# Causal masking and row maximum of the scores moved from mask matmuls plus a reduce on PE and DVE to a fused add-and-max on DVE

A Trainium2 kernel in raw Bass, reviewed for correctness before it was run.

## The reference

~~~python
import numpy as np
import jax
import jax.numpy as jnp
def _softmax(x, axis=-1):
    return jax.nn.softmax(x, axis=axis)
def _gelu(x):
    return jax.nn.gelu(x, approximate=True)
def _silu(x):
    return jax.nn.silu(x)
def _sigmoid(x):
    return jax.nn.sigmoid(x)
def _layernorm(x, axis=-1, eps=1e-05):
    m = jnp.mean(x, axis=axis, keepdims=True)
    v = jnp.var(x, axis=axis, keepdims=True)
    return (x - m) / jnp.sqrt(v + eps)
def _scatter_add(tgt, idx, src, axis=0):
    return tgt.at[idx].add(src)
def _segment_sum(src, seg, n):
    return jax.ops.segment_sum(src, seg, n)
kernel_name = 'mk_seq_postln_d1_jaxref_r8_642313'
def setup_inputs(seed: int=0):
    np.random.seed(seed)
    _w = jnp.asarray
    def _L0_attn_setup():
        import jax, jax.numpy as jnp
        import numpy as np
        D_MODEL = 128
        NUM_HEADS = 16
        HEAD_DIM = D_MODEL // NUM_HEADS
        ALPHA = 1.0
        key = jax.random.key(seed)
        ks = jax.random.split(key, 9)
        B, T, D = (2, 256, D_MODEL)
        s = 1.0 / np.sqrt(D)
        inp = {'x': jax.random.normal(ks[0], (B, T, D), dtype=jnp.float32), 'Wq': jax.random.uniform(ks[1], (D, D), jnp.float32, -s, s), 'bq': jax.random.uniform(ks[2], (D,), jnp.float32, -s, s), 'Wk': jax.random.uniform(ks[3], (D, D), jnp.float32, -s, s), 'bk': jax.random.uniform(ks[4], (D,), jnp.float32, -s, s), 'Wv': jax.random.uniform(ks[5], (D, D), jnp.float32, -s, s), 'bv': jax.random.uniform(ks[6], (D,), jnp.float32, -s, s), 'Wo': jax.random.uniform(ks[7], (D, D), jnp.float32, -s, s), 'bo': jax.random.uniform(ks[8], (D,), jnp.float32, -s, s)}
        return inp
    _L0_attn_in = _L0_attn_setup()
    def _L0_ffn_setup():
        import jax, jax.numpy as jnp
        import numpy as np
        D_IN, D_HID = (128, 512)
        def _ternary(key, shape):
            return jax.random.randint(key, shape, -1, 2).astype(jnp.float32)
        def _tlin(x, w, s):
            return jnp.einsum('bsi,oi->bso', x, w) * s
        key = jax.random.key(seed)
        ks = jax.random.split(key, 12)
        inv = lambda fan: 1.0 / np.sqrt(fan).astype(np.float32)
        return {'x': jax.random.normal(ks[0], (4, 256, D_IN), dtype=jnp.float32), 'w1_w': _ternary(ks[1], (D_HID, D_IN)), 'w1_s': jax.random.uniform(ks[2], (D_HID,), dtype=jnp.float32) * inv(D_IN), 'w2_w': _ternary(ks[3], (D_HID, D_IN)), 'w2_s': jax.random.uniform(ks[4], (D_HID,), dtype=jnp.float32) * inv(D_IN), 'h1_w': _ternary(ks[5], (D_HID, D_HID)), 'h1_s': jax.random.uniform(ks[6], (D_HID,), dtype=jnp.float32) * inv(D_HID), 'h2_w': _ternary(ks[7], (D_HID, D_HID)), 'h2_s': jax.random.uniform(ks[8], (D_HID,), dtype=jnp.float32) * inv(D_HID), 'w3_w': _ternary(ks[9], (D_IN, D_HID)), 'w3_s': jax.random.uniform(ks[10], (D_IN,), dtype=jnp.float32) * inv(D_HID)}
    _L0_ffn_in = _L0_ffn_setup()
    _d = {'L0_attn_x': _L0_attn_in['x'], 'L0_attn_Wq': _L0_attn_in['Wq'], 'L0_attn_bq': _L0_attn_in['bq'], 'L0_attn_Wk': _L0_attn_in['Wk'], 'L0_attn_bk': _L0_attn_in['bk'], 'L0_attn_Wv': _L0_attn_in['Wv'], 'L0_attn_bv': _L0_attn_in['bv'], 'L0_attn_Wo': _L0_attn_in['Wo'], 'L0_attn_bo': _L0_attn_in['bo'], 'L0_ffn_w1_w': _L0_ffn_in['w1_w'], 'L0_ffn_w1_s': _L0_ffn_in['w1_s'], 'L0_ffn_w2_w': _L0_ffn_in['w2_w'], 'L0_ffn_w2_s': _L0_ffn_in['w2_s'], 'L0_ffn_h1_w': _L0_ffn_in['h1_w'], 'L0_ffn_h1_s': _L0_ffn_in['h1_s'], 'L0_ffn_h2_w': _L0_ffn_in['h2_w'], 'L0_ffn_h2_s': _L0_ffn_in['h2_s'], 'L0_ffn_w3_w': _L0_ffn_in['w3_w'], 'L0_ffn_w3_s': _L0_ffn_in['w3_s']}
    _x0 = _d['L0_attn_x']
    _d['L0_attn_x'] = jax.random.normal(jax.random.fold_in(jax.random.key(seed), 1), (32, 256, 128), dtype=_x0.dtype)
    del _x0
    return _d
def reference(L0_attn_x, L0_attn_Wq, L0_attn_bq, L0_attn_Wk, L0_attn_bk, L0_attn_Wv, L0_attn_bv, L0_attn_Wo, L0_attn_bo, L0_ffn_w1_w, L0_ffn_w1_s, L0_ffn_w2_w, L0_ffn_w2_s, L0_ffn_h1_w, L0_ffn_h1_s, L0_ffn_h2_w, L0_ffn_h2_s, L0_ffn_w3_w, L0_ffn_w3_s):
    def _L0_attn_ref(x, Wq, bq, Wk, bk, Wv, bv, Wo, bo):
        import jax, jax.numpy as jnp
        import numpy as np
        D_MODEL = 128
        NUM_HEADS = 16
        HEAD_DIM = D_MODEL // NUM_HEADS
        ALPHA = 1.0
        B, T, D = x.shape
        H, hd = (NUM_HEADS, HEAD_DIM)
        def split_heads(y):
            return y.reshape(B, T, H, hd).transpose(0, 2, 1, 3)
        Q = split_heads(x @ Wq.T + bq)
        K = split_heads(x @ Wk.T + bk)
        V = split_heads(x @ Wv.T + bv)
        scores = jnp.einsum('bhid,bhjd->bhij', Q, K) / jnp.sqrt(jnp.float32(hd))
        t = jnp.arange(T)
        delta = t[:, None] - t[None, :]
        causal_mask = delta < 0
        decay = jnp.where(causal_mask, 0.0, -delta.astype(jnp.float32) ** ALPHA)
        scores = jnp.where(causal_mask, -jnp.inf, scores) + decay
        attn = jax.nn.softmax(scores, axis=-1)
        out = jnp.einsum('bhij,bhjd->bhid', attn, V)
        out = out.transpose(0, 2, 1, 3).reshape(B, T, D)
        return out @ Wo.T + bo
    def _L0_ffn_ref(x, w1_w, w1_s, w2_w, w2_s, h1_w, h1_s, h2_w, h2_s, w3_w, w3_s):
        import jax, jax.numpy as jnp
        import numpy as np
        D_IN, D_HID = (128, 512)
        def _ternary(key, shape):
            return jax.random.randint(key, shape, -1, 2).astype(jnp.float32)
        def _tlin(x, w, s):
            return jnp.einsum('bsi,oi->bso', x, w) * s
        h = jax.nn.silu(_tlin(x, w1_w, w1_s)) * _tlin(x, w2_w, w2_s)
        h = jax.nn.gelu(_tlin(h, h1_w, h1_s), approximate=False)
        h = jax.nn.gelu(_tlin(h, h2_w, h2_s), approximate=False)
        return _tlin(h, w3_w, w3_s)
    x = L0_attn_x
    x = _layernorm(x + _L0_attn_ref(x, L0_attn_Wq, L0_attn_bq, L0_attn_Wk, L0_attn_bk, L0_attn_Wv, L0_attn_bv, L0_attn_Wo, L0_attn_bo), axis=-1)
    x = _layernorm(x + _L0_ffn_ref(x, L0_ffn_w1_w, L0_ffn_w1_s, L0_ffn_w2_w, L0_ffn_w2_s, L0_ffn_h1_w, L0_ffn_h1_s, L0_ffn_h2_w, L0_ffn_h2_s, L0_ffn_w3_w, L0_ffn_w3_s), axis=-1)
    return x
_drawn_inputs = setup_inputs
def setup_inputs(seed=0):
    import zlib
    import numpy as np
    out = dict(_drawn_inputs(seed))
    spreads = {}
    factors = {'L0_attn_bq': 8.0,
     'L0_attn_bk': 8.0,
     'L0_ffn_w1_w': 8.0,
     'L0_ffn_w1_s': 8.0,
     'L0_ffn_w2_w': 8.0,
     'L0_ffn_w2_s': 8.0,
     'L0_ffn_h1_w': 8.0,
     'L0_ffn_h1_s': 8.0,
     'L0_ffn_h2_w': 8.0,
     'L0_ffn_h2_s': 8.0,
     'L0_ffn_w3_w': 8.0,
     'L0_ffn_w3_s': 8.0}
    for name, (base, spread) in spreads.items():
        noise = np.random.default_rng([zlib.crc32(name.encode()), seed]).standard_normal(out[name].shape)
        drawn = base * np.exp(spread * noise) if base else spread * noise
        out[name] = jnp.asarray(drawn.astype(out[name].dtype))
    for name, factor in factors.items():
        out[name] = (out[name] * factor).astype(out[name].dtype)
    return out
~~~

## The kernel before

This version passed the check below.

Parts that the change does not touch are left out, as marked.

~~~python
from contextlib import ExitStack
import numpy as np
import concourse.bass as bass
from concourse import mybir
F32 = mybir.dt.float32
F32R = mybir.dt.float32r
BF16 = mybir.dt.bfloat16
I32 = mybir.dt.int32
ALU = mybir.AluOpType
ACT = mybir.ActivationFunctionType
AX_X = mybir.AxisListType.X
P = 128
B, T, D = 32, 256, 128
H, HD = 16, 8
FF = 512
KT = FF // P
PAIRS = B // 2
TOK = 2 * T
TT = TOK // P
U, C = 4, 4
BIG = -(2.0 ** 100)
EPS = 1e-5
ROW_DATA, ROW_MAX, ROWS = 4, 28, 30
Q_PARTS, K_PARTS = "hlh", "hhl"
AFTER_S = {
    0: [("gu", 0), ("pv", 1, 3)], 1: [("gu", 1), ("araw", 1), ("ghi", 0)], 2: [("gu", 2), ("atr", 1), ("anorm", 1), ("ghi", 1)],
    3: [("gu", 3), ("ghi", 2)], 4: [("atT", 1), ("ghi", 3), ("table", "gelu")],
    5: [("wo",), ("h", 1, 0)], 6: [("h", 1, 1), ("qx",)], 7: [("h", 1, 2), ("qq",)],
    8: [("h", 1, 3)], 9: [("mT", 0), ("qhi",), ("qstack",)], 10: [("h", 2, 0), ("zt", 1), ("lnstat", 1), ("rstd", 1)],
    11: [("h", 2, 1)], 12: [("lnnorm", 1), ("h", 2, 2)], 13: [("h", 2, 3)], 14: [("qk",), ("table", "exp")],
}
AFTER_ST = {
    0: [("w3",)], 1: [("mT", 1), ("res2",)], 2: [("khi",), ("kstack",), ("qv",)], 4: [("zt", 2), ("lnstat", 2)], 5: [("rstd", 2)],
    6: [("x1t",)], 7: [("lnnorm", 2)], 8: [("xload",), ("x1split",)], 11: [("araw", 0)], 13: [("atr", 0), ("anorm", 0)],
    15: [("atT", 0), ("table", "silu")],
}
HP = H // 2
def make_schedule():
    steps = []
    for n in range(2 * HP):
        steps.append(("s", n // HP, n % HP))
        if n % HP == HP - 1:
            steps.append(("max", n // HP))
        steps += AFTER_S.get(n, [])
    for n in range(2 * HP):
# ... lines 46 to 55 left out
SCHEDULE = make_schedule()
STAGE_L = [("pv", 1, 3), ("araw", 1), ("atr", 1), ("anorm", 1), ("atT", 1),
           ("wo",), ("zt", 1), ("lnstat", 1), ("rstd", 1), ("lnnorm", 1), ("x1t",), ("x1split",)]
PAIR_OF_STAGE = {"Q": 1, "A": 0, "L": -1, "F": -2, "X": 2, "T": 0}
# ... lines 60 to 67 left out
F_UNITS = [(n, m) for m in range(KT) for n in ("g", "u")] + [
    ("h", i, m) for i in (1, 2) for m in range(KT)] + [("w3",), ("zt", 2)]
F_BY_ACT = [u for u in F_UNITS if u[0] in "gh"]
ONE_KINDS = ("qx", "qq", "qk", "qv", "mT", "atr", "atT", "wo", "zt", "x1t")
TABLES = [s for s in SCHEDULE if s[0] == "table"]
ONE_UNITS = [s for s in SCHEDULE if s[0] in ONE_KINDS and s != ("zt", 2)]
def build_layer(nc, x, wq, wk, wv, wo, vecs, bv, w1, w2, h1, h2, w3, qrows, krows, out):
    ctx = ExitStack()
    with ctx:
        def sb(name, shape, dt=F32):
            return ctx.enter_context(nc.sbuf_tensor(name, shape, dt))
        def sem(name):
            return ctx.enter_context(nc.semaphore(name))
        class Signal:
            def __init__(self, name, per, unit=1):
                self.sem, self.per, self.unit = sem(name), per, unit
            def wait(self, eng, pair, k=None):
                v = (pair * self.per + (self.per if k is None else k)) * self.unit
                if isinstance(v, int) and v <= 0:
                    return
                eng.wait_ge(self.sem, v)
        wq_sb, wk_sb = sb("wq_sb", [P, D]), sb("wk_sb", [P, D])
        wv_sb, wo_sb = sb("wv_sb", [P, D]), sb("wo_sb", [P, D])
        vec_sb = sb("vec_sb", [P, 4 + 4 * KT])
        bq_scaled = sb("bq_scaled", [P, 1])
        bv_sb = sb("bv_sb", [P, D])
        ident = sb("ident", [P, P])
        ident_bf = sb("ident_bf", [P, P], BF16)
        mask2 = sb("mask2", [P, 2, P], BF16)
        neg_half = sb("neg_half", [P, TT])
        ones_col = sb("ones_col", [P, 1])
        SPLIT = (("w1", FF), ("w2", FF), ("h1", KT * FF), ("h2", KT * FF), ("w3", KT * D))
        w_hi = {n: sb(n + "_hi", [P, c], F32R) for n, c in SPLIT}
        w_lo = {n: sb(n + "_lo", [P, c], F32R) for n, c in SPLIT}
        lo_max = sb("lo_max", [P, sum(c for _, c in SPLIT) // FF])
        lo_all = sb("lo_all", [P, 1])
        lo_flag = sb("lo_flag", [1, 1])
        table_in, table_out = sb("table_in", [1, 1]), sb("table_out", [1, 1])
        x_tok = sb("x_tok", [P, TT, D])
        xT = [sb(f"xT{i}", [P, TOK]) for i in range(2)]
        qk32 = [sb("q32", [P, TOK]), sb("k32", [P, TOK])]
        qk_hi = [sb("q_hi", [P, TOK], F32R), sb("k_hi", [P, TOK], F32R)]
        qk_lo = [sb("q_lo", [P, TOK], F32R), sb("k_lo", [P, TOK], F32R)]
        qs = [sb(f"qs{i}", [P, U, TOK], F32R) for i in range(2)]
        ks = [sb(f"ks{i}", [P, U, TOK], F32R) for i in range(2)]
        vst = [sb(f"vst{i}", [P, TT, U, C, 32]) for i in range(2)]
        mx3 = sb("mx3", [P, C, U, 3])
        m32 = sb("m32", [P, 2, C, U])
        mhl = sb("mhl", [P, 2, C, 2, U])
        mT_sb = sb("mT_sb", [32, T], F32R)
        pt = [sb(f"pt{i}", [P, C, 3 * P]) for i in range(U)]
        raw = sb("raw", [P, TOK])
        rT = sb("rT", [P, 4, P])
        rec = sb("rec", [P, 4, C, 2])
        attn = sb("attn", [P, 2, D])
        attT = sb("attT", [P, TOK])
        zT = [sb(f"zT{i}", [P, TOK]) for i in (1, 2)]
        st6 = [sb(f"st6_{i}", [P, TT, 6]) for i in (1, 2)]
        mv = [sb(f"mv{i}", [P, TT, 2]) for i in (1, 2)]
        ve = [sb(f"ve{i}", [P, TT]) for i in (1, 2)]
        rstd = [sb(f"rstd{i}", [P, TT]) for i in (1, 2)]
        x1 = sb("x1", [P, TT, D])
        x1T = [sb(f"x1T{i}", [P, TOK]) for i in range(2)]
        x1hi, x1lo = sb("x1hi", [P, TOK], F32R), sb("x1lo", [P, TOK], F32R)
        sg = sb("sg", [P, 2, TOK])
        hf = sb("hf", [P, 4, TOK])
        h_hi = [sb(f"hhi{i}", [P, KT, TOK], F32R) for i in range(2)]
        h_lo = [sb(f"hlo{i}", [P, KT, TOK], F32R) for i in range(2)]
        o_tok = sb("o_tok", [P, TT, D])
        ps = ctx.enter_context(nc.psum_tensor("ps", [P, 8, TOK], F32))
        SCORE, FB, PVB, ONE = ((0, 1), (2, 3)), (4, 5), 6, 7
        LN_BANK = (ONE, FB[1])
        proj_in = sem("proj_in")
        rows_in = sem("rows_in")
        ffn_in = sem("ffn_in")
        bq_ready = sem("bq_ready")
        pool_const, vst_zero = sem("pool_const"), sem("vst_zero")
        rows_done = sem("rows_done")
        split_hi, split_lo, split_mx = sem("split_hi"), sem("split_lo"), sem("split_mx")
        lo_summed, lo_product, flag_ready = sem("lo_summed"), sem("lo_product"), sem("flag_ready")
        x_loaded = Signal("x_loaded", 1, 16)
        q_full = Signal("q_full", 4)
        xT_ready = Signal("xT_ready", 1)
        qk32_ready = Signal("qk32_ready", 2)
        qkhi_ready = Signal("qkhi_ready", 2)
        qklo_ready = Signal("qklo_ready", 2)
        v_ready = Signal("v_ready", 2)
        stacked = Signal("stacked", 24, 16)
        s_full = Signal("s_full", 2 * HP)
        s_free = Signal("s_free", 2 * HP)
        m_step = Signal("m_step", 8)
        mT_full = Signal("mT_full", 2)
        mT_ready = Signal("mT_ready", 2)
        m_sent = Signal("m_sent", 8, 16)
        t_full = Signal("t_full", 2 * HP)
        t_free = Signal("t_free", 2 * HP)
        masked = Signal("masked", 2 * HP)
        pv_done = Signal("pv_done", 8)
        raw_ready = Signal("raw_ready", 2)
        at_full = Signal("at_full", 4)
        rT_ready = Signal("rT_ready", 2)
        rec_ready = Signal("rec_ready", 2)
        attn_ready = Signal("attn_ready", 8)
        attT_ready = Signal("attT_ready", 2)
        l_full = Signal("l_full", 3)
        e_full = Signal("e_full", 2)
        f_full = Signal("f_full", 4 * KT)
        f_act = Signal("f_act", len(F_BY_ACT))
        f_dve = Signal("f_dve", KT)
        zT_ready = [Signal(f"zT{i}_ready", 1) for i in (1, 2)]
        ln_stats = [Signal(f"ln{i}_stats", TT) for i in (1, 2)]
# ... lines 179 to 202 left out
        def wait_score_banks(eng, n, pair):
            if n < 2:
                t_free.wait(eng, pair - 1, n - 2 + 2 * HP + 1)
            elif n < 2 * HP + 2:
                s_free.wait(eng, pair, n - 1)
            else:
                t_free.wait(eng, pair, n - 2 * HP - 1)
# ... lines 210 to 243 left out
        spare = [hf[:, m, :] for m in range(4)] + [b[:] for b in (x1T[0], zT[0], zT[1], attT, raw)] + [
            b[:].rearrange("p j d -> p (j d)") for b in (x1, o_tok)]
        pieces = [(name, slice(c, c + FF)) for name, cols in SPLIT for c in range(0, cols, FF)]
        staged = [(name, cols, buf) for (name, cols), buf in zip(pieces, spare)]
        assert len(pieces) == len(spare)
        steps_passed = {n: sem("passed_" + n) for n in ("sp", "dve", "pool")}
        def carry(eng, name):
            eng.sem_inc(steps_passed[name], 1)
        block = ctx.enter_context(nc.Block())
        @block.sync
        def _(sp):
# ... lines 255 to 259 left out
            sp.dma_start(bv_sb[:], bv.broadcast_to([P, D])).then_inc(proj_in, 16)
            for i, src in enumerate((qrows, krows)):
                sp.dma_start(sg[:, i, :], src).then_inc(rows_in, 16)
            sp.dma_start(wo_sb[:], wo).then_inc(ffn_in, 16)
            src = {"w1": w1, "w2": w2, "h1": h1, "h2": h2, "w3": w3}
            for name, cols, buf in staged:
                sp.dma_start(buf, src[name][:, cols]).then_inc(ffn_in, 16)
            sp.wait_ge(rows_done, ROWS_DONE)
            def slot(t, par, stages, before):
                for s, q, p in steps(t, par, stages):
# ... lines 270 to 274 left out
                    elif kind in ("qstack", "kstack"):
# ... lines 276 to 280 left out
                        carry(sp, "sp")
                        for part, letter in enumerate((Q_PARTS, K_PARTS)[w]):
                            src = (qk_hi if letter == "h" else qk_lo)[w]
                            for c in range(C):
                                r = 32 * c + ROW_DATA + HD * part
                                sp.dma_start(stack[r:r + HD, :, :].bitcast(F32),
                                             src[32 * c:32 * c + 32, :].bitcast(F32)
# ... lines 288 to 304 left out
        def _(pe):
            def slot_program(split_weights):
                def ff_group(acc, name, col, hi, lo, wait_hi, wait_lo):
                    n = len(col)
                    for k in range(n):
                        wait_hi(k)
                        pe.matmul(acc, w_hi[name][:, col[k]:col[k] + P], hi(k), start=(k == 0), stop=False)
                        if split_weights:
                            pe.matmul(acc, w_lo[name][:, col[k]:col[k] + P], hi(k),
                                      start=False, stop=False)
                    for k in range(n):
                        wait_lo(k)
                        last = pe.matmul(acc, w_hi[name][:, col[k]:col[k] + P], lo(k),
                                         start=False, stop=(k == n - 1))
                    return last
                def slot(t, par, stages, before):
                    for s, q, p in steps(t, par, stages):
# ... lines 322 to 324 left out
                        if kind == "qx":
                            x_loaded.wait(pe, q)
                            for j in range(TT):
                                last = pe.transpose(ps[:, ONE, j * P:(j + 1) * P], x_tok[:, j, :], ident[:])
                            last.then_inc(q_full.sem, 1)
                        elif kind in ("qq", "qk"):
                            w = ("qq", "qk").index(kind)
                            xT_ready.wait(pe, q)
                            pe.matmul(ps[:, ONE, :], (wq_sb, wk_sb)[w][:], xT[p][:],
                                      start=True, stop=True).then_inc(q_full.sem, 1)
                        elif kind == "qv":
                            for j in range(TT):
                                last = pe.matmul(ps[:, ONE, j * P:(j + 1) * P], xT[p][:, j * P:(j + 1) * P],
                                                 wv_sb[:], start=True, stop=True)
                            last.then_inc(q_full.sem, 1)
                        elif kind == "s":
                            _, b, n = s
                            u, banks = n // 2, SCORE[n % 2]
                            if (b, n) == (0, 0):
                                stacked.wait(pe, q)
                            wait_score_banks(pe, HP * b + n, q)
                            heads = []
                            for e, bank in enumerate(banks):
                                c = 2 * (n % 2) + e
                                rows = slice(32 * c, 32 * c + ROW_MAX)
                                heads.append((bank, qs[p][rows, u, b * T:(b + 1) * T],
                                              ks[p][rows, u, b * T:(b + 1) * T]))
                            for bank, qr, kr in heads:
                                pe.matmul(ps[:, bank, 0:T], qr[:, P:T], kr, start=True, stop=False,
                                          skip_group_check=True)
                            for bank, qr, kr in heads:
                                pe.matmul(ps[:, bank, T:T + P], qr[:, 0:P], kr[:, 0:P], start=False,
                                          stop=False, skip_group_check=True)
                            for bank, qr, kr in heads:
                                last = pe.matmul(ps[:, bank, P:T + P], ident_bf[:],
                                                 mask2[:].rearrange("p a k -> p (a k)"),
                                                 start=False, stop=True, skip_group_check=True)
                            last.then_inc(s_full.sem, 1)
                        elif kind == "mT":
                            b = s[1]
                            m_step.wait(pe, q, 4 * b + 4)
                            for it in range(2):
                                last = pe.transpose(ps[0:32, ONE, it * P:(it + 1) * P],
                                                    mhl[:, it].rearrange("p c a u -> p (c a u)"), ident[:])
                            last.then_inc(mT_full.sem, 1)
                        elif kind == "st":
                            _, b, n = s
                            u, banks = n // 2, SCORE[n % 2]
                            if n == 0:
                                m_sent.wait(pe, q, 4 * b + 4)
                            wait_score_banks(pe, 2 * HP + HP * b + n, q)
                            for e, bank in enumerate(banks):
                                c = 2 * (n % 2) + e
                                qr = qs[p][32 * c:32 * c + ROWS, u, b * T:(b + 1) * T]
                                kr = ks[p][32 * c:32 * c + ROWS, u, b * T:(b + 1) * T]
                                pe.matmul(ps[:, bank, 0:P], kr[:, P:T], qr[:, P:T], start=True, stop=False,
                                          skip_group_check=True)
                                last = pe.matmul(ps[:, bank, P:P + T], kr[:, 0:P], qr, start=False,
                                                 stop=True, skip_group_check=True)
                            last.then_inc(t_full.sem, 1)
                        elif kind == "pv":
# ... lines 386 to 393 left out
                            for kb in (0, 1):
                                for c in range(C):
                                    acc = ps[32 * c:32 * c + 32, PVB, o + P * kb:o + T]
                                    pr = pt[u][:, c, P:P + T] if kb == 0 else pt[u][:, c, 0:P]
                                    last = pe.matmul(acc, vst[p][:, 2 * b + kb, u, c, :], pr,
                                                     start=(kb == 0 and not odd), stop=(kb == 1 and odd == 1),
                                                     skip_group_check=True)
                            last.then_inc(pv_done.sem, 1)
                        elif kind == "atr":
                            raw_ready.wait(pe, q, s[1] + 1)
                            for j in range(4):
                                last = pe.transpose(ps[:, ONE, j * P:(j + 1) * P], raw[:, j * P:(j + 1) * P],
                                                    ident[:])
                            last.then_inc(at_full.sem, 1)
                        elif kind == "atT":
                            attn_ready.wait(pe, q, 4 * s[1] + 4)
                            for j in range(2):
                                last = pe.transpose(ps[:, ONE, j * P:(j + 1) * P], attn[:, j, :], ident[:])
                            last.then_inc(at_full.sem, 1)
                        elif kind == "wo":
                            attT_ready.wait(pe, q)
                            pe.matmul(ps[:, ONE, :], wo_sb[:], attT[:], start=True, stop=True
                                      ).then_inc(l_full.sem, 1)
                        elif kind == "zt":
# ... lines 418 to 421 left out
                            for j in range(TT):
                                last = pe.transpose(ps[:, LN_BANK[n], j * P:(j + 1) * P],
                                                    zT[n][:, j * P:(j + 1) * P], ident[:])
                            last.then_inc((l_full, e_full)[n].sem, 1)
                        elif kind == "x1t":
                            ln_part[0].wait(pe, q)
                            for j in range(TT):
                                last = pe.transpose(ps[:, ONE, j * P:(j + 1) * P], x1[:, j, :], ident[:])
                            last.then_inc(l_full.sem, 1)
                        elif kind == "gu":
# ... lines 432 to 461 left out
                return slot
            pe.wait_ge(pool_const, POOL_CONSTS)
            pe.wait_ge(proj_in, 16 * PROJ_LOADS)
            first_slot(slot_program(split_weights=False))
            pe.wait_ge(lo_summed, 1)
            v_ready.wait(pe, 0)
            pe.matmul(ps[0:1, ONE, 0:1], lo_all[:], ones_col[:], start=True, stop=True).then_inc(lo_product, 1)
            pe.wait_ge(flag_ready, 1)
            flag = pe.value_load(lo_flag[0:1, 0:1].bitcast(I32))
            with pe.If(flag == 0):
                later_slots(pe, slot_program(split_weights=False))
            with pe.Else():
                later_slots(pe, slot_program(split_weights=True))
        @block.scalar
        def _(act):
            act.wait_ge(proj_in, 16 * PROJ_LOADS)
            nc.scalar.mul(bq_scaled[:], vec_sb[:, 0:1], float(HD) ** -0.5).then_inc(bq_ready, 1)
            act.wait_ge(bq_ready, 1)
            act.wait_ge(pool_const, POOL_CONSTS)
            def slot(t, par, stages, before):
                for s, q, p in steps(t, par, stages):
# ... lines 483 to 495 left out
                    elif kind == "st":
                        _, b, n = s
                        u, c = n // 2, 2 * (n % 2)
                        first, last = SCORE[n % 2]
                        t_full.wait(act, q, HP * b + n + 1)
                        if c == 0:
                            pv_done.wait(act, q, U * (b - 1) + u + 1)
                        nc.scalar.activation(pt[u][:, c:c + 2, :], ps[:, first:last + 1, 0:3 * P],
                                             ACT.Exp).then_inc(t_free.sem, 1)
                    elif s == ("araw", 1):
# ... lines 506 to 557 left out
            act.wait_ge(ffn_in, 16 * (1 + len(staged)))
            for name, cols, buf in staged:
                nc.scalar.copy(w_hi[name][:, cols], buf).then_inc(split_hi, 1)
            later_slots(act, slot)
        @block.vector
        def _(dve):
            dve.wait_ge(rows_in, 32)
            for i in range(2):
                for w, stack in enumerate((qs[i], ks[i])):
                    for u in range(U):
                        nc.vector.tensor_copy(stack[:, u, :], sg[:, w, :]).then_inc(rows_done, 1)
            dve.wait_ge(vst_zero, 2)
            for i in range(2):
                for odd in range(2):
                    for j in range(TT):
                        nc.vector.memset(vst[i][:, j, odd::2, :, 16 * odd + HD:16 * odd + HD + 1],
                                         1.0).then_inc(rows_done, 1)
            dve.wait_ge(rows_done, ROWS_DONE)
            dve.wait_ge(proj_in, 16 * PROJ_LOADS)
            dve.wait_ge(pool_const, POOL_CONSTS)
            def slot(t, par, stages, before):
                for s, q, p in steps(t, par, stages):
                    kind = s[0]
                    if kind in ("qhi", "khi"):
                        w = ("qhi", "khi").index(kind)
                        qk32_ready.wait(dve, q, w + 1)
                        stacked.wait(dve, q - 1)
                        nc.vector.tensor_copy(qk_hi[w][:], qk32[w][:]).then_inc(qkhi_ready.sem, 1)
                        qkhi_ready.wait(dve, q, w + 1)
                        nc.vector.tensor_tensor(qk_lo[w][:], qk32[w][:], qk_hi[w][:].bitcast(F32),
                                                ALU.subtract).then_inc(qklo_ready.sem, 1)
                    elif kind == "qv":
                        q_full.wait(dve, q, 4)
                        pv_done.wait(dve, q - 2)
                        pv = ps[:, ONE, :].rearrange("p (j v e c d) -> p j v e c d", j=TT, v=2, e=2, c=C)
                        bb = bv_sb[:].rearrange("p (j v e c d) -> p j v e c d", j=1, v=2, e=2, c=C)
                        vv = vst[p][:].rearrange("p j (v e) c d -> p j v e c d", e=2)
                        for odd in range(2):
                            nc.vector.tensor_tensor(
                                vv[:, :, :, odd, :, 16 * odd:16 * odd + HD],
                                pv[:, :, :, odd],
                                bb[:, :, :, odd].broadcast_to([P, TT, 2, C, HD]),
                                ALU.add).then_inc(v_ready.sem, 1)
                    elif kind == "s":
                        _, b, n = s
                        u, c = n // 2, 2 * (n % 2)
                        first, last = SCORE[n % 2]
                        s_full.wait(dve, q, HP * b + n + 1)
                        if n == 0:
                            m_step.wait(dve, q, 4 * b)
                        nc.vector.tensor_reduce(
                            mx3[:, c:c + 2, u, :],
                            ps[:, first:last + 1, 0:3 * P].rearrange("p e (a k) -> p e a k", a=3),
                            AX_X, ALU.max).then_inc(s_free.sem, 1)
                    elif kind == "max":
                        b = s[1]
                        s_free.wait(dve, q, HP * (b + 1))
                        nc.vector.tensor_tensor(m32[:, 1], mx3[:, :, :, 0], mx3[:, :, :, 1],
                                                ALU.max).then_inc(m_step.sem, 1)
                        nc.vector.tensor_copy(m32[:, 0], mx3[:, :, :, 2]).then_inc(m_step.sem, 1)
                        m_step.wait(dve, q, 4 * b + 2)
                        mT_full.wait(dve, q, b)
                        nc.vector.tensor_scalar(mhl[:, :, :, 0].bitcast(F32R), m32[:], -1.0, None,
                                                ALU.mult).then_inc(m_step.sem, 1)
                        m_step.wait(dve, q, 4 * b + 3)
                        for it in range(2):
                            last = nc.vector.scalar_tensor_tensor(
                                out=mhl[:, it, :, 1], in0=m32[:, it], scalar=-1.0,
                                in1=mhl[:, it, :, 0], op0=ALU.mult, op1=ALU.subtract)
                        last.then_inc(m_step.sem, 1)
                    elif kind == "mT":
                        b = s[1]
                        mT_full.wait(dve, q, b + 1)
                        m_sent.wait(dve, q, 4 * b)
                        nc.vector.tensor_copy(mT_sb[:], ps[0:32, ONE, 0:T]).then_inc(mT_ready.sem, 1)
                    elif s == ("araw", 0):
                        pv_done.wait(dve, q, 4)
                        at_full.wait(dve, q - 1, 3)
                        nc.vector.tensor_copy(raw[:], ps[:, PVB, :]).then_inc(raw_ready.sem, 1)
                    elif kind == "anorm":
                        b = s[1]
                        rT_ready.wait(dve, q, b + 1)
                        rv = rT[:].rearrange("p a (c e k) -> p a c e k", c=C, e=2)
                        nc.vector.reciprocal(rec[:], rv[:, :, :, :, HD]).then_inc(rec_ready.sem, 1)
                        rec_ready.wait(dve, q, b + 1)
                        at_full.wait(dve, q, 2 * b)
                        for half in range(2):
                            for it in range(2):
                                a = 2 * half + it
                                o = attn[:, it, 64 * half:64 * half + 64].rearrange(
                                    "p (e c d) -> p c e d", e=2, c=C)
                                nc.vector.tensor_tensor(
                                    o, rv[:, a, :, :, 0:HD],
                                    rec[:, a].unsqueeze(3).broadcast_to([P, C, 2, HD]),
                                    ALU.mult).then_inc(attn_ready.sem, 1)
                    elif kind == "wo":
                        l_full.wait(dve, q, 1)
                        l_full.wait(dve, q - 1, 2)
                        nc.vector.scalar_tensor_tensor(
                            out=zT[0][:], in0=ps[:, ONE, :], scalar=vec_sb[:, 2:3],
                            in1=xT[p][:], op0=ALU.add, op1=ALU.add).then_inc(zT_ready[0].sem, 1)
                    elif kind == "lnstat":
                        n = s[1] - 1
                        (l_full, e_full)[n].wait(dve, q, 2)
                        ln_part[n].wait(dve, q - 1)
                        for j in range(TT):
                            nc.vector.bn_stats(st6[n][:, j, :], ps[:, LN_BANK[n], j * P:(j + 1) * P]
                                               ).then_inc(ln_stats[n].sem, 1)
                        for j in range(TT):
                            if j == 0:
                                ln_stats[n].wait(dve, q)
                                carry(dve, "dve")
                            nc.vector.bn_aggr(mv[n][:, j, :], st6[n][:, j, :]).then_inc(ln_mv[n].sem, 1)
                    elif kind == "lnnorm":
                        n = s[1] - 1
# ... lines 673 to 678 left out
                        for j in range(TT):
                            nc.vector.tensor_scalar(
                                dst[:, j, :], ps[:, LN_BANK[n], j * P:(j + 1) * P], mv[n][:, j, 0:1],
                                rstd[n][:, j:j + 1], ALU.subtract, ALU.mult).then_inc(ln_part[n].sem, 1)
                    elif kind == "x1split":
                        x1T_ready.wait(dve, q)
                        f_full.wait(dve, q - 1, 2 * KT)
                        nc.vector.tensor_copy(x1hi[:], x1T[p][:]).then_inc(x1hi_ready.sem, 1)
                        x1hi_ready.wait(dve, q)
                        nc.vector.tensor_tensor(x1lo[:], x1T[p][:], x1hi[:].bitcast(F32),
                                                ALU.subtract).then_inc(x1lo_ready.sem, 1)
                    elif kind == "gu":
# ... lines 691 to 694 left out
                        hlo_ready.wait(dve, q, m - 3)
                        nc.vector.scalar_tensor_tensor(
                            out=hf[:, m % 4, :], in0=ps[:, FB[unit[0] == "u"], :],
                            scalar=vec_sb[:, 4 + KT + m:5 + KT + m], in1=sg[:, m % 2, :],
                            op0=ALU.mult, op1=ALU.mult).then_inc(f_dve.sem, 1)
                    elif kind == "res2":
                        e_full.wait(dve, q, 1)
                        e_full.wait(dve, q - 1, 2)
                        nc.vector.scalar_tensor_tensor(
                            out=zT[1][:], in0=ps[:, FB[0], :], scalar=vec_sb[:, 3:4],
                            in1=x1T[p][:], op0=ALU.mult, op1=ALU.add).then_inc(zT_ready[1].sem, 1)
            first_slot(slot)
            dve.wait_ge(ffn_in, 16 * (1 + len(staged)))
            for n, (name, cols, buf) in enumerate(staged):
                dve.wait_ge(split_hi, n + 1)
                nc.vector.tensor_tensor(w_lo[name][:, cols], buf, w_hi[name][:, cols].bitcast(F32),
                                        ALU.subtract).then_inc(split_lo, 1)
                dve.wait_ge(split_lo, n + 1)
                nc.vector.tensor_reduce(lo_max[:, n:n + 1], w_lo[name][:, cols].bitcast(F32), AX_X, ALU.max,
                                        apply_absolute_value=True).then_inc(split_mx, 1)
            dve.wait_ge(split_mx, len(staged))
            nc.vector.tensor_reduce(lo_all[:], lo_max[:], AX_X, ALU.max).then_inc(lo_summed, 1)
            dve.wait_ge(lo_product, 1)
            nc.vector.tensor_copy(lo_flag[:], ps[0:1, ONE, 0:1]).then_inc(flag_ready, 1)
            later_slots(dve, slot)
        @block.gpsimd
        def _(pool):
            nc.gpsimd.memset(ident[:], 0.0).then_inc(pool_const, 1)
            nc.gpsimd.memset(ident_bf[:], 0.0).then_inc(pool_const, 1)
            nc.gpsimd.memset(mask2[:], 0.0).then_inc(pool_const, 1)
            nc.gpsimd.memset(neg_half[:], -0.5).then_inc(pool_const, 1)
            nc.gpsimd.memset(ones_col[:], 1.0).then_inc(pool_const, 1)
            nc.gpsimd.memset(table_in[:], 0.0).then_inc(pool_const, 1)
            pool.wait_ge(pool_const, 6)
            for m in (ident, ident_bf):
                nc.gpsimd.affine_select(out=m[:], in_=m[:], compare_op=ALU.not_equal, fill=1.0, base=0,
                                        pattern=[[-1, P]], channel_multiplier=1).then_inc(pool_const, 1)
            nc.gpsimd.affine_select(out=mask2[:], in_=mask2[:], compare_op=ALU.is_ge, fill=BIG, base=0,
                                    pattern=[[0, 2], [-1, P]], channel_multiplier=1).then_inc(pool_const, 1)
            for i in range(2):
                nc.gpsimd.memset(vst[i][:], 0.0).then_inc(vst_zero, 1)
            def slot(t, par, stages, before):
                for s, q, p in steps(t, par, stages):
                    kind = s[0]
                    if kind == "sel":
                        _, b, n = s
                        u, c = n // 2, 2 * (n % 2)
                        t_free.wait(pool, q, HP * b + n + 1)
                        carry(pool, "pool")
                        diag = pt[u][:, c:c + 2, 0:2 * P]
                        nc.gpsimd.affine_select(out=diag, in_=diag, compare_op=ALU.is_ge, fill=0.0, base=0,
                                                pattern=[[0, 2], [0, 2], [1, P]],
                                                channel_multiplier=-1).then_inc(masked.sem, 1)
                    elif kind == "rstd":
                        n = s[1] - 1
                        ln_mv[n].wait(pool, q)
                        carry(pool, "pool")
                        nc.gpsimd.tensor_scalar(ve[n][:], mv[n][:, :, 1], EPS, None, ALU.add
                                                ).then_inc(ln_ve[n].sem, 1)
                        ln_ve[n].wait(pool, q)
                        nc.gpsimd.tensor_tensor(rstd[n][:], ve[n][:], neg_half[:], ALU.pow
                                                ).then_inc(ln_rstd[n].sem, 1)
                    elif kind in ("gu", "h"):
                        layer, m = (0, s[1]) if kind == "gu" else (s[1], s[2])
                        n = layer * KT + m
                        if layer:
                            hhi_ready.wait(pool, q, n - KT + 1)
                        else:
                            h0hi_ready.wait(pool, q, m + 1)
                        nc.gpsimd.tensor_tensor(h_lo[layer % 2][:, m, :], hf[:, n % 4, :],
                                                h_hi[layer % 2][:, m, :].bitcast(F32),
                                                ALU.subtract).then_inc(hlo_ready.sem, 1)
            first_slot(slot)
            later_slots(pool, slot)
PROJ_LOADS = 5
POOL_CONSTS = 9
ROWS_DONE = 4 * U + 4 * TT
def stack_rows():
    pos = np.tile(np.arange(T), 2).astype(np.float32)
    q = np.zeros((C, 32, TOK), np.float32)
    k = np.zeros((C, 32, TOK), np.float32)
    q[:, 0], k[:, 0] = 1.0, pos
    q[:, 1], k[:, 1] = -pos, 1.0
    for row, edge in ((2, 64), (3, 192)):
        q[:, row], k[:, row] = np.where(pos < edge, BIG, 0.0), (pos >= edge)
    k[:, ROW_MAX:ROW_MAX + 2] = 1.0
    return q.reshape(P, TOK), k.reshape(P, TOK)
def kernel(**inputs):
    import concourse.bacc as _bacc
    from concourse import mybir as _mybir
    from concourse.bass_utils import run_bass_kernel_spmd as _run
    a = {k: np.asarray(v) for k, v in inputs.items()}
    order = np.arange(D).reshape(U, C, HD).transpose(1, 2, 0).reshape(-1)
    def tiles(w):
        o, i = w.shape
        return w.T.reshape(i // P, P, o).transpose(1, 0, 2).reshape(P, -1)
# ... lines 791 to 803 left out
    }
    nc = _bacc.Bacc("TRN2", target_bir_lowering=False, num_devices=1)
    feed, args = {}, []
    for name, v in arrays.items():
        feed[f"in_{name}"] = np.ascontiguousarray(v)
        args.append(nc.dram_tensor(f"in_{name}", v.shape, _mybir.dt.from_np(v.dtype), kind="ExternalInput").ap())
    out = nc.dram_tensor("out_0", (PAIRS, P, TT, D), F32, kind="ExternalOutput").ap()
# ... lines 811 to 815 left out
~~~

## The change

The score step used to add the causal mask with a third matmul per bank. DVE then reduced three 128-column blocks into `mx3`, and the `max` step merged those blocks into `m32`. The new version drops that matmul and its bf16 identity. DVE adds one `[P, T]` mask and takes the row maximum in a single `tensor_tensor_reduce` per head and query half, accumulating straight into `m32`. This takes work off PE, shortens the `max` step to three operations, and reduces `m_step` to four increments per pair.

~~~diff
--- before.py
+++ after.py
@@ -18,8 +18,9 @@
 TOK = 2 * T
 TT = TOK // P
 U, C = 4, 4
 BIG = -(2.0 ** 100)
+LOWEST = -3.0e38
 EPS = 1e-5
 ROW_DATA, ROW_MAX, ROWS = 4, 28, 30
 Q_PARTS, K_PARTS = "hlh", "hhl"
 AFTER_S = {
@@ -91,10 +92,9 @@
         vec_sb = sb("vec_sb", [P, 4 + 4 * KT])
         bq_scaled = sb("bq_scaled", [P, 1])
         bv_sb = sb("bv_sb", [P, D])
         ident = sb("ident", [P, P])
-        ident_bf = sb("ident_bf", [P, P], BF16)
-        mask2 = sb("mask2", [P, 2, P], BF16)
+        causal = sb("causal", [P, T], BF16)
         neg_half = sb("neg_half", [P, TT])
         ones_col = sb("ones_col", [P, 1])
         SPLIT = (("w1", FF), ("w2", FF), ("h1", KT * FF), ("h2", KT * FF), ("w3", KT * D))
         w_hi = {n: sb(n + "_hi", [P, c], F32R) for n, c in SPLIT}
@@ -110,9 +110,9 @@
         qk_lo = [sb("q_lo", [P, TOK], F32R), sb("k_lo", [P, TOK], F32R)]
         qs = [sb(f"qs{i}", [P, U, TOK], F32R) for i in range(2)]
         ks = [sb(f"ks{i}", [P, U, TOK], F32R) for i in range(2)]
         vst = [sb(f"vst{i}", [P, TT, U, C, 32]) for i in range(2)]
-        mx3 = sb("mx3", [P, C, U, 3])
+        masked_s = sb("masked_s", [P, 2, T], BF16)
         m32 = sb("m32", [P, 2, C, U])
         mhl = sb("mhl", [P, 2, C, 2, U])
         mT_sb = sb("mT_sb", [32, T], F32R)
         pt = [sb(f"pt{i}", [P, C, 3 * P]) for i in range(U)]
@@ -154,9 +154,9 @@
         v_ready = Signal("v_ready", 2)
         stacked = Signal("stacked", 24, 16)
         s_full = Signal("s_full", 2 * HP)
         s_free = Signal("s_free", 2 * HP)
-        m_step = Signal("m_step", 8)
+        m_step = Signal("m_step", 4)
         mT_full = Signal("mT_full", 2)
         mT_ready = Signal("mT_ready", 2)
         m_sent = Signal("m_sent", 8, 16)
         t_full = Signal("t_full", 2 * HP)
@@ -352,18 +352,14 @@
                             for bank, qr, kr in heads:
                                 pe.matmul(ps[:, bank, 0:T], qr[:, P:T], kr, start=True, stop=False,
                                           skip_group_check=True)
                             for bank, qr, kr in heads:
-                                pe.matmul(ps[:, bank, T:T + P], qr[:, 0:P], kr[:, 0:P], start=False,
-                                          stop=False, skip_group_check=True)
-                            for bank, qr, kr in heads:
-                                last = pe.matmul(ps[:, bank, P:T + P], ident_bf[:],
-                                                 mask2[:].rearrange("p a k -> p (a k)"),
-                                                 start=False, stop=True, skip_group_check=True)
+                                last = pe.matmul(ps[:, bank, T:T + P], qr[:, 0:P], kr[:, 0:P], start=False,
+                                                 stop=True, skip_group_check=True)
                             last.then_inc(s_full.sem, 1)
                         elif kind == "mT":
                             b = s[1]
-                            m_step.wait(pe, q, 4 * b + 4)
+                            m_step.wait(pe, q, 2 * b + 2)
                             for it in range(2):
                                 last = pe.transpose(ps[0:32, ONE, it * P:(it + 1) * P],
                                                     mhl[:, it].rearrange("p c a u -> p (c a u)"), ident[:])
                             last.then_inc(mT_full.sem, 1)
@@ -603,24 +599,22 @@
                         u, c = n // 2, 2 * (n % 2)
                         first, last = SCORE[n % 2]
                         s_full.wait(dve, q, HP * b + n + 1)
                         if n == 0:
-                            m_step.wait(dve, q, 4 * b)
-                        nc.vector.tensor_reduce(
-                            mx3[:, c:c + 2, u, :],
-                            ps[:, first:last + 1, 0:3 * P].rearrange("p e (a k) -> p e a k", a=3),
-                            AX_X, ALU.max).then_inc(s_free.sem, 1)
+                            m_step.wait(dve, q, 2 * b)
+                        for e, bank in enumerate((first, last)):
+                            for it, cols, mask in ((1, slice(0, T), causal[:]), (0, slice(T, T + P), causal[:, P:T])):
+                                part = nc.vector.tensor_tensor_reduce(
+                                    masked_s[:, it, 0:cols.stop - cols.start], ps[:, bank, cols], mask, 1.0, LOWEST,
+                                    ALU.add, ALU.max, m32[:, it, c + e, u:u + 1])
+                        part.then_inc(s_free.sem, 1)
                     elif kind == "max":
                         b = s[1]
                         s_free.wait(dve, q, HP * (b + 1))
-                        nc.vector.tensor_tensor(m32[:, 1], mx3[:, :, :, 0], mx3[:, :, :, 1],
-                                                ALU.max).then_inc(m_step.sem, 1)
-                        nc.vector.tensor_copy(m32[:, 0], mx3[:, :, :, 2]).then_inc(m_step.sem, 1)
-                        m_step.wait(dve, q, 4 * b + 2)
                         mT_full.wait(dve, q, b)
                         nc.vector.tensor_scalar(mhl[:, :, :, 0].bitcast(F32R), m32[:], -1.0, None,
                                                 ALU.mult).then_inc(m_step.sem, 1)
-                        m_step.wait(dve, q, 4 * b + 3)
+                        m_step.wait(dve, q, 2 * b + 1)
                         for it in range(2):
                             last = nc.vector.scalar_tensor_tensor(
                                 out=mhl[:, it, :, 1], in0=m32[:, it], scalar=-1.0,
                                 in1=mhl[:, it, :, 0], op0=ALU.mult, op1=ALU.subtract)
@@ -719,19 +713,17 @@
             later_slots(dve, slot)
         @block.gpsimd
         def _(pool):
             nc.gpsimd.memset(ident[:], 0.0).then_inc(pool_const, 1)
-            nc.gpsimd.memset(ident_bf[:], 0.0).then_inc(pool_const, 1)
-            nc.gpsimd.memset(mask2[:], 0.0).then_inc(pool_const, 1)
+            nc.gpsimd.memset(causal[:], 0.0).then_inc(pool_const, 1)
             nc.gpsimd.memset(neg_half[:], -0.5).then_inc(pool_const, 1)
             nc.gpsimd.memset(ones_col[:], 1.0).then_inc(pool_const, 1)
             nc.gpsimd.memset(table_in[:], 0.0).then_inc(pool_const, 1)
-            pool.wait_ge(pool_const, 6)
-            for m in (ident, ident_bf):
-                nc.gpsimd.affine_select(out=m[:], in_=m[:], compare_op=ALU.not_equal, fill=1.0, base=0,
-                                        pattern=[[-1, P]], channel_multiplier=1).then_inc(pool_const, 1)
-            nc.gpsimd.affine_select(out=mask2[:], in_=mask2[:], compare_op=ALU.is_ge, fill=BIG, base=0,
-                                    pattern=[[0, 2], [-1, P]], channel_multiplier=1).then_inc(pool_const, 1)
+            pool.wait_ge(pool_const, 5)
+            nc.gpsimd.affine_select(out=ident[:], in_=ident[:], compare_op=ALU.not_equal, fill=1.0, base=0,
+                                    pattern=[[-1, P]], channel_multiplier=1).then_inc(pool_const, 1)
+            nc.gpsimd.affine_select(out=causal[:], in_=causal[:], compare_op=ALU.is_ge, fill=BIG, base=P,
+                                    pattern=[[-1, T]], channel_multiplier=1).then_inc(pool_const, 1)
             for i in range(2):
                 nc.gpsimd.memset(vst[i][:], 0.0).then_inc(vst_zero, 1)
             def slot(t, par, stages, before):
                 for s, q, p in steps(t, par, stages):
@@ -766,9 +758,9 @@
                                                 ALU.subtract).then_inc(hlo_ready.sem, 1)
             first_slot(slot)
             later_slots(pool, slot)
 PROJ_LOADS = 5
-POOL_CONSTS = 9
+POOL_CONSTS = 7
 ROWS_DONE = 4 * U + 4 * TT
 def stack_rows():
     pos = np.tile(np.arange(T), 2).astype(np.float32)
     q = np.zeros((C, 32, TOK), np.float32)
~~~

## The check

The check is the build for the chip, then a run in the instruction-level simulator with its race detector on. The run must end, and the outputs must be finite and agree with the reference within bounds. The ways it can end:

A. it passes
B. a data race: two accesses to the same memory (SBUF, PSUM or DRAM) that nothing orders, a PSUM bank conflict among them
C. a semaphore race: a wait that different increments can meet, or an increment or clear that is not ordered with a wait and can change what the wait sees
D. deadlock or hang: instructions wait on each other for ever, whether the build finds the cycle, the simulator stops, or the run times out
E. NaN or inf turns up in an output or on the way
F. wrong values: finite, but they differ from the reference by more than the check allows
G. a read of memory that was never written or still holds another tile's data, or an access out of bounds
H. the build refuses the kernel: no space, an operand or instruction that the hardware rules do not allow, or a check of the builder such as low-precision accumulation
I. the chip stops the program with an error

## The review, before the run

**Mask.** `causal` keeps `P + p - k >= 0`. For columns 0:T (queries 128..255, all keys) this is k <= 128 + p. `causal[:, P:T]` gives k' <= p for columns T:T+P. Both match the two score blocks. `BIG` is exact in bf16. Even three of them added stay finite, and `LOWEST` lies below them.

**PSUM.** The first matmul has `start=True` and clears the bank's bits. The second, at T:T+P, has `start=False` and overwrites there. The `st` step already uses this pattern with one `stop=True`, so 0:3P is fully written before `s_full`. Each DVE instruction has one PSUM operand.

**Score bank reuse.** `s_free` rises once per step, on the last of four instructions. The existing `last.then_inc(m_step.sem, 1)` after two DVE operations relies on the same in-order completion. `wait_score_banks` keeps its counts.

**Constants.** Five memsets plus two selects make 7, equal to `POOL_CONSTS`. Pool waits for 5 before the selects. DVE waits for 7 before any slot.

**`m_step`.** There are two increments per `max`, so four per pair. The DVE waits are 2b and 2b+1, and the PE wait is 2b+2. At b=1 of pair q, PE waits for 4q+4, which the second `max` supplies. There is no deadlock.

**`m32`.** Each (it, head) element is written once per b. `s_free.wait(dve, q, HP * (b + 1))` precedes the read. `m_step.wait(dve, q, 2 * b)` retires the previous `max` before the rewrite. `mhl` keeps its `mT_full` wait.

**Numerics.** Even if the maximum were rounded through bf16, it is only the softmax shift, because the ones column in `vst` normalises. Nothing reads `masked_s`, so its precision and uninitialised bytes do not matter.

**`masked_s`: the place that deserves least trust.** It has two regions, indexed by `it`, and no semaphore. Within one `s` step the order is:
- e=0, it=1 writes `masked_s[:, 1, 0:256]`
- e=0, it=0 writes `masked_s[:, 0, 0:128]`
- e=1, it=1 writes `masked_s[:, 1, 0:256]` again
- e=1, it=0 writes `masked_s[:, 0, 0:128]` again

Only the fourth instruction increments anything, and DVE waits for nothing between them. The third can therefore issue while the first has not been observed complete. The next step repeats the conflict: its `s_full` wait need not depend on the immediately preceding `s_free`, since PE alternates two bank pairs.

Program order on DVE is not treated as sufficient elsewhere in this kernel. `ln_part[n].wait(dve, q - 1)` has DVE wait for its own `lnnorm` before `mv` is rewritten. The wait at n == 0 does the same for `m32`. The Trainium skill's VectorE page shows that back-to-back DVE operations without a semaphore overlap enough for stale same-engine reads. A detector that orders accesses only by observed completion reports this as write against write, although the bytes are dead and the values would come out right.

The counter-argument is that DVE is an in-order queue, so two writes land in order and a detector may exempt that case. PE's unsynchronised accumulation into one bank passes, but accumulation can be a special case. No line in the shown DVE code rewrites the same bytes without an intervening wait, so nothing shown closes the suspicion.

**Builder.** The positional order of `tensor_tensor_reduce` and a bf16 elementwise output beside an fp32 accumulator could be refused. The reduction is a max into fp32, so a low-precision complaint is less likely.

The first failure expected is a same-engine write-write race on `masked_s`, in the first `s` step.

A 0.25, B 0.56, C 0.02, D 0.02, E 0.01, F 0.03, G 0.01, H 0.09, I 0.01

Forecast: B

## The result

The version failed with a data race.

~~~text
RaceCondition: Single-core race (core 0)
WRITE(masked_s) without proper synchronization with prior op WRITE(masked_s) which is DVE instruction #63, but this WRITE is only synchronized with DVE instructions through #62.
Prior Instruction I-10158 : DVE TENSOR_TENSOR_REDUCE_ADD_MAX wait:S[s_full]>=1 out=[dt.bfloat16@masked_s_set+256:[[512, 128], [1, 256]], dt.float32@m32_set+16:[[32, 128], [1, 1]]] in=[dt.float32@ps_set:[[4096, 128], [1, 256]], dt.bfloat16@causal_set:[[256, 128], [1, 256]], -300000000000000000000000000000000000000, 1] isa_opcode=174 verify=True op_name=TENSOR_TENSOR_REDUCE_ADD_MAX rd1_en=True subdim=0 shape=CustomDveShape.TTSS imm2=0.0 row=1 perf_max=0 stateful=False 
Current Instruction I-10160 : DVE TENSOR_TENSOR_REDUCE_ADD_MAX out=[dt.bfloat16@masked_s_set+256:[[512, 128], [1, 256]], dt.float32@m32_set+20:[[32, 128], [1, 1]]] in=[dt.float32@ps_set+512:[[4096, 128], [1, 256]], dt.bfloat16@causal_set:[[256, 128], [1, 256]], -300000000000000000000000000000000000000, 1] isa_opcode=174 verify=True op_name=TENSOR_TENSOR_REDUCE_ADD_MAX rd1_en=True subdim=0 shape=CustomDveShape.TTSS imm2=0.0 row=1 perf_max=0 stateful=False 
~~~

## The repair

A later version passed the same check. Against the failing version:

~~~diff
--- before.py
+++ after.py
@@ -105,19 +105,18 @@
         table_in, table_out = sb("table_in", [1, 1]), sb("table_out", [1, 1])
         x_tok = sb("x_tok", [P, TT, D])
         xT = [sb(f"xT{i}", [P, TOK]) for i in range(2)]
         qk32 = [sb("q32", [P, TOK]), sb("k32", [P, TOK])]
         qk_hi = [sb("q_hi", [P, TOK], F32R), sb("k_hi", [P, TOK], F32R)]
         qk_lo = [sb("q_lo", [P, TOK], F32R), sb("k_lo", [P, TOK], F32R)]
         qs = [sb(f"qs{i}", [P, U, TOK], F32R) for i in range(2)]
         ks = [sb(f"ks{i}", [P, U, TOK], F32R) for i in range(2)]
         vst = [sb(f"vst{i}", [P, TT, U, C, 32]) for i in range(2)]
-        masked_s = sb("masked_s", [P, 2, T], BF16)
         m32 = sb("m32", [P, 2, C, U])
         mhl = sb("mhl", [P, 2, C, 2, U])
         mT_sb = sb("mT_sb", [32, T], F32R)
         pt = [sb(f"pt{i}", [P, C, 3 * P]) for i in range(U)]
         raw = sb("raw", [P, TOK])
         rT = sb("rT", [P, 4, P])
         rec = sb("rec", [P, 4, C, 2])
         attn = sb("attn", [P, 2, D])
         attT = sb("attT", [P, TOK])
@@ -595,22 +594,23 @@
                                 bb[:, :, :, odd].broadcast_to([P, TT, 2, C, HD]),
                                 ALU.add).then_inc(v_ready.sem, 1)
                     elif kind == "s":
                         _, b, n = s
                         u, c = n // 2, 2 * (n % 2)
                         first, last = SCORE[n % 2]
                         s_full.wait(dve, q, HP * b + n + 1)
                         if n == 0:
                             m_step.wait(dve, q, 2 * b)
+                        carry(dve, "dve")
                         for e, bank in enumerate((first, last)):
                             for it, cols, mask in ((1, slice(0, T), causal[:]), (0, slice(T, T + P), causal[:, P:T])):
                                 part = nc.vector.tensor_tensor_reduce(
-                                    masked_s[:, it, 0:cols.stop - cols.start], ps[:, bank, cols], mask, 1.0, LOWEST,
+                                    ps[:, bank, cols], ps[:, bank, cols], mask, 1.0, LOWEST,
                                     ALU.add, ALU.max, m32[:, it, c + e, u:u + 1])
                         part.then_inc(s_free.sem, 1)
                     elif kind == "max":
                         b = s[1]
                         s_free.wait(dve, q, HP * (b + 1))
                         mT_full.wait(dve, q, b)
                         nc.vector.tensor_scalar(mhl[:, :, :, 0].bitcast(F32R), m32[:], -1.0, None,
                                                 ALU.mult).then_inc(m_step.sem, 1)
                         m_step.wait(dve, q, 2 * b + 1)
~~~

## Which parts matter

Each of these was run through the same check:

- only the part of the repair at lines 604 to 604 (from `for e, bank in enumerate((first, last)):`) of the failing version: failed with a data race, as before
- only the part of the repair at lines 607 to 607 (from `masked_s[:, it, 0:cols.stop - cols.start], ps[:, bank, cols], mask, 1.`) of the failing version: passed the check

## Why

The fault is a scratch destination with fewer regions than the loop has writers. In the `s` step, four `tensor_tensor_reduce` instructions write `masked_s[:, it, 0:cols.stop - cols.start]`. That address depends on `it` and not on `e`. The four instructions come in the order (e=0, it=1), (e=0, it=0), (e=1, it=1), (e=1, it=0), so the third rewrites the 256 columns of the first and the fourth rewrites the 128 columns of the second.

No wait stands between them. The waits `s_full.wait(dve, q, HP * b + n + 1)` and `m_step.wait(dve, q, 2 * b)` come before the loop. The only increment, `part.then_inc(s_free.sem, 1)`, comes after it.

The message can be decoded exactly.
- The prior instruction waits for `S[s_full]>=1`, which is q=0, b=0, n=0.
- Its `m32` offset is 16. With 16 elements per `it`, that is it=1, c+e=0, u=0. It reads `ps` at offset 0, which is bank 0.
- The current instruction's `m32` offset is 20, so it=1, c+e=1, u=0. It reads `ps+512`, which is bank 1.
- Both write `masked_s_set+256`, the region of it=1.

These are the first and third instructions of the very first `s` step. The current instruction shows no wait, and the detector knows DVE complete only through #62 while the prior write is #63. Program order on the DVE queue does not count for the detector as ordering two writes to the same bytes.

The `m32` accumulators do not collide, because each instruction has its own column `m32[:, it, c + e, u:u + 1]`.

The repair line that decides is the changed destination: `ps[:, bank, cols], ps[:, bank, cols], mask, 1.0, LOWEST,`. Each instruction now writes back over the scores it reads. The four destinations in a step are two banks times two column ranges, and all are disjoint.

Adjacent steps use different bank pairs. Among the score steps of one pair of batches, a bank pair returns only after PE has passed `s_free.wait(eng, pair, n - 1)` and DVE has then waited for the new `s_full`, so that reuse is ordered across engines. The scores are dead after the maximum, since the next use of a bank begins with a `start=True` matmul. The output is fp32 in PSUM, a 4-byte write.

Run alone, this line passed. It cures the fault by removing the shared bytes rather than hiding the report.

The added `carry(dve, "dve")` alone still failed with a data race. It increments a semaphore once before the loop and adds no wait between the four instructions, so it cannot separate the first and third writes. It is not needed for this check. What it serves is not settled by the runs. Deleting the `masked_s` declaration only frees space.

The evidence does not settle two things. The report stops at the first pair, so it does not say whether the reuse of `masked_s` from one step to the next would also be flagged. PE's wait for step n covers `s_free` only through step n-2, which suggests that it would. Other candidate cures, such as a wait between the two heads or a scratch region per instruction and per bank pair, were not run.

## On a chip

Wrong results from this race are unlikely on a chip. By the code, no line reads `masked_s`, which the change itself introduced, so whichever write lands last leaves dead bytes while the maxima go to separate `m32` columns. The VectorE skill page measures stale same-engine reads without a semaphore, but nothing shown measures two unordered DVE writes.

## The review in hindsight

The forecast of B was right, and so were the buffer, the engine and the place. The deciding step was listing the four writes of one step in issue order and noting that "Only the fourth instruction increments anything, and DVE waits for nothing between them." The decoded message matches its first and third entries, in the first `s` step.

The review also weighed the tempting defence that an in-order queue needs no ordering. It answered with the kernel's own habit, the DVE self-waits `ln_part[n].wait(dve, q - 1)` and `m_step.wait(dve, q, 2 * b)`. It said that the bytes are dead, which the code bears out; that the values would come out right was not tested, since the run stopped at the race. The remark on adjacent steps is sound from `wait_score_banks`, though the run stopped before it could show that.

The builder worry about argument order and the bf16 output did not materialise: the kernel was built and ran as far as the race.

## What to carry to other kernels

When a fused instruction replaces a plain reduction, it may gain an elementwise output, as here, and even an unwanted output is a write that the race detector tracks. For each rewrite of a scratch region on DVE, look for a wait or an explicit drain that covers the completion of the earlier write; a wait on something else does not count. Here a shared scratch region was reported as a write-write race although nothing reads it. Program order in one DVE queue did not count as ordering here. In this kernel a destination that existing semaphores already hand over, the operand itself, dead afterwards, passed.
